# A change to a kernel

A Trainium2 kernel in Tile for eight cores. Each change is traced through the code before it is run; then its result is given, and at the end why.

## The inputs

From the reference program:

~~~python
kernel_name = 'mk_adaln_d1_jaxref_r4_6be65d'
~~~

The reference program's inputs, by name, type and shape, before any split over the cores:

~~~text
L0_attn_x: bfloat16 [2, 2048, 256]
L0_attn_Wq: bfloat16 [256, 256]
L0_attn_Wk: bfloat16 [256, 256]
L0_attn_Wv: bfloat16 [256, 256]
L0_attn_Wo: bfloat16 [256, 256]
L0_ffn_w1s: bfloat16 [256, 1024]
L0_ffn_w2s: bfloat16 [256, 1024]
L0_ffn_w3s: bfloat16 [1024, 256]
L0_ffn_W1: bfloat16 [8, 256, 1024]
L0_ffn_W2: bfloat16 [8, 256, 1024]
L0_ffn_W3: bfloat16 [8, 1024, 256]
L0_ffn_Wg: bfloat16 [256, 8]
L0_c: bfloat16 [2, 256]
L0_wmod: bfloat16 [256, 1536]
~~~

## The kernel

This version passes the check below.

~~~python
import numpy as np
import concourse.bass as bass
from concourse import mybir
from concourse.libnrt import PhysicalAddress, get_dma_mask_from_physical, logical_to_physical_core_id
F32 = mybir.dt.float32
F32R = mybir.dt.float32r
BF = mybir.dt.bfloat16
I32 = mybir.dt.int32
AF = mybir.ActivationFunctionType
OP = mybir.AluOpType
AX = mybir.AxisListType
PSUM = bass.MemoryType.PSUM
C = 64
NE = 8
WB = 6
NWARM = 8
SHIFT = 43.0
CAP = SHIFT + 70.0
def input_shard_spec():
    return {"L0_c": ("core_a", None)}
def kernel(tc, ins, outs):
    nc = tc.nc
    V, A, G, T, SY = nc.vector, nc.scalar, nc.gpsimd, nc.tensor, nc.sync
    mm = T.matmul
    x_d = ins["L0_attn_x"][:, :, :].rearrange("b s d -> (b s) d")
    out_d = outs[0][:, :, :].rearrange("b s d -> (b s) d")
    pid = nc.partition_id()
    with (
        tc.tile_pool(name="const", bufs=1) as cp,
        tc.tile_pool(name="wts", bufs=1) as wp,
        tc.tile_pool(name="work", bufs=1) as kp,
        tc.tile_pool(name="ps", bufs=1, space=PSUM) as pp,
        tc.tile_pool(name="tmp", bufs=2) as at,
    ):
        def bank(i, shape, dtype=F32):
            return pp.tile(shape, dtype, name=f"b{i}", tag=f"b{i}", bufs=1)
        rot = {"m": 0, "s": 0}
        def mbank(shape, dtype=F32):
            rot["m"] += 1
            return bank(6 + rot["m"] % 2, shape, dtype)
        def sbank(shape, dtype=F32, n=4):
            rot["s"] += 1
            return bank((0, 1, 2, 3, 5)[rot["s"] % n], shape, dtype)
        ak_cm = tc.tile_pool(name="akeep", bufs=1)
        ak = ak_cm.__enter__()
        xt = kp.tile([128, 5, 256], BF, name="xt")
        halo = ((pid * 4 + 31) % 32) * 128
        cT = cp.tile([128, 2], BF, name="cT")
        wmod = ak.tile([128, 2, 1536], BF, name="wmod")
        wmod_d = ins["L0_wmod"][:, :].rearrange("(k p) d -> p k d", p=128)
        flag = cp.tile([128, 1], F32, name="flag")
        wg = cp.tile([128, 2, 8], BF, name="wg")
        wnat = {n: ak.tile([128, 2, 256], BF, name="nat" + n) for n in ("Wq", "Wk", "Wv", "Wo")}
        flag_t = nc.inline_tensor(np.repeat(np.array([[0.0], [1], [1], [1], [0], [1], [1], [1]], np.float32), 128, 1))
        def load_w(eng, n):
            eng.dma_start(wnat[n][:], ins["L0_attn_" + n][:, :].rearrange("(k p) d -> p k d", p=128))
        x_own = x_d[bass.ds(pid * 512, 512), :].rearrange("(n p) d -> p n d", p=128)
        A.dma_start(cT[:], ins["L0_c"][:, :].rearrange("o (k p) -> p (o k)", p=128))
        SY.dma_start(xt[:, 0, :], x_d[bass.ds(halo, 128), :])
        SY.dma_start(xt[:, 1, :], x_own[:, 0, :])
        A.dma_start(wmod[:, :, 0:512], wmod_d[:, :, 0:512])
        load_w(SY, "Wk")
        load_w(SY, "Wq")
        SY.dma_start(xt[:, 2:5, :], x_own[:, 1:4, :])
        load_w(SY, "Wv")
        SY.dma_start(flag[:], flag_t[bass.ds(pid, 1), :].rearrange("a p -> p a"))
        load_w(SY, "Wo")
        SY.dma_start(wmod[:, :, 512:1536], wmod_d[:, :, 512:1536])
        SY.dma_start(wg[:], ins["L0_ffn_Wg"][:, :].rearrange("(k p) e -> p k e", p=128))
        w1, w2, w3 = [], [], []
        def load_ffn(e, pool):
            w1.append(pool.tile([128, 2, 1024], BF, name=f"w1_{e}"))
            w2.append(pool.tile([128, 2, 1024], BF, name=f"w2_{e}"))
            w3.append(pool.tile([128, 8, 256], BF, name=f"w3_{e}"))
            if e == 0:
                a, b, c = ins["L0_ffn_w1s"][:, :], ins["L0_ffn_w2s"][:, :], ins["L0_ffn_w3s"][:, :]
            else:
                a, b, c = (ins["L0_ffn_" + n][e - 1, :, :] for n in ("W1", "W2", "W3"))
            SY.dma_start(w1[e][:], a.rearrange("(k p) n -> p k n", p=128))
            SY.dma_start(w2[e][:], b.rearrange("(k p) n -> p k n", p=128))
            SY.dma_start(w3[e][:], c.rearrange("(k p) n -> p k n", p=128))
        ET = mybir.EngineType
        manual = tc.manual_schedule(engines={ET.PE, ET.Activation, ET.DVE, ET.Pool})
        manual.__enter__()
        ones = cp.tile([128, 128], F32, name="ones")
        V.memset(ones[:], 1.0)
        warm = cp.tile([128, 1], F32, name="warm")
        A.activation(warm[:], ones[:, 0:1], AF.Exp)
        wsrc = cp.tile([128, 512], BF, name="wsrc")
        V.memset(wsrc[:], 0.0)
        identb = cp.tile([128, 128], BF, name="identb")
        G.affine_select(identb[:], ones[:], [[1, 128]], OP.is_equal, 0.0, base=0, channel_multiplier=-1)
        identf = cp.tile([128, 128], F32, name="identf")
        G.affine_select(identf[:], ones[:], [[1, 128]], OP.is_equal, 0.0, base=0, channel_multiplier=-1)
        pio = cp.tile([128, 2], I32, name="pio")
        G.iota(pio[:], [[0, 2]], base=0, channel_multiplier=1)
        V.tensor_scalar(pio[:], pio[:], 4, 1, OP.logical_shift_right, OP.bitwise_and)
        eo = cp.tile([128, 2], F32, name="eo")
        V.tensor_copy(eo[:, 1:2], pio[:, 1:2])
        V.tensor_scalar(eo[:, 0:1], pio[:, 0:1], -1.0, 1.0, OP.mult, OP.add)
        nhalf = cp.tile([128, 5], F32, name="nhalf")
        G.memset(nhalf[:], -0.5)
        maskU = cp.tile([128, 2, 128], mybir.dt.int8, name="maskU")
        G.affine_select(maskU[:], ones[:].unsqueeze(1).to_broadcast([128, 2, 128]), [[0, 2], [-1, 128]], OP.is_gt, 0.0, base=0, channel_multiplier=1)
        gbc = kp.tile([128, 2, 256], F32, name="gbc")
        x2 = kp.tile([128, 4, 256], F32, name="x2")
        h2n = kp.tile([128, 4, 256], BF, name="h2n")
        h2Th = kp.tile([128, 2, 512], BF, name="h2Th")
        oh = kp.tile([128, 4, 8], BF, name="oh")
        S = kp.tile([128, 4, NE * C], BF, name="S")
        outt = kp.tile([128, 4, 256], BF, name="outt")
        slot = kp.tile([128, 4], F32, name="slot")
        posv = kp.tile([128, 4], F32, name="posv")
        rc = kp.tile([128, 4, 16], F32, name="rc")
        acts = kp.tile([128, 2, 8, 256], BF, name="acts")
        V1 = ak.tile([128, 5, 16, 32], F32, name="V1")
        Dv = ak.tile([128, 4, 16, 32], F32, name="Dv")
        q_eo = ak.tile([128, 2, 4, 2, 128], F32, name="q_eo")
        kT = ak.tile([128, 2, 640], F32, name="kT")
        wps = bank(4, [128, 512])
        for _ in range(NWARM):
            mm(wps[:], wsrc[:, 0:128], wsrc[:], start=True, stop=True)
        Ub = cp.tile([128, 128], BF, name="Ub")
        G.affine_select(Ub[:], ones[:], [[1, 128]], OP.is_gt, 0.0, base=0, channel_multiplier=-1)
        onesb = cp.tile([128, 128], BF, name="onesb")
        G.memset(onesb[:], 1.0)
        iotap = cp.tile([128, NE // 2], F32, name="iotap")
        G.iota(iotap[:], [[128, NE // 2]], base=0, channel_multiplier=1, allow_small_or_imprecise_dtypes=True)
        iota8 = cp.tile([128, NE], F32, name="iota8")
        G.iota(iota8[:], [[1, NE]], base=0, channel_multiplier=0, allow_small_or_imprecise_dtypes=True)
        iotar = cp.tile([128, NE * C], F32, name="iotar")
        G.iota(iotar[:], [[1, NE * C]], base=0, channel_multiplier=0, allow_small_or_imprecise_dtypes=True)
        G.memset(Dv[:, 1:4, :, 16:32], 0.0)
        G.memset(V1[:, 1:5, :, 16:32], 1.0)
        def filler(n, i):
            wps = bank(i, [128, 512])
            for _ in range(n):
                mm(wps[:], wsrc[:, 0:128], wsrc[:], start=True, stop=True)
        st = ak.tile([128, 5, 6], F32, name="st")
        mv = ak.tile([128, 5, 2], F32, name="mv")
        rs = ak.tile([128, 5], F32, name="rs")
        xn = ak.tile([128, 5, 256], F32, name="xn")
        def stats(i):
            V.bn_stats(st[:, i, :], xt[:, i, :])
            V.bn_aggr(mv[:, i, :], st[:, i, :])
        def rstd(lo, hi):
            V.tensor_scalar(rs[:, lo:hi], mv[:, lo:hi, 1], 1e-5, None, OP.add)
            G.tensor_tensor(rs[:, lo:hi], rs[:, lo:hi], nhalf[:, lo:hi], OP.pow)
        def norm(lo, hi):
            for i in range(lo, hi):
                V.tensor_scalar(xn[:, i, :], xt[:, i, :], mv[:, i, 0:1], rs[:, i : i + 1], OP.subtract, OP.mult)
        cf = cp.tile([128, 2], F32, name="cf")
        ce = cp.tile([128, 2], F32, name="ce")
        sc = cp.tile([128, 2], F32, name="sc")
        s3 = cp.tile([128, 2, 3], BF, name="s3")
        sr = cp.tile([128, 2], F32, name="sr")
        V.tensor_scalar(cf[:], cT[:], -80.0, None, OP.max)
        A.activation(ce[:], cf[:], AF.Exp, scale=-1.0)
        V.tensor_scalar(ce[:], ce[:], 1.0, None, OP.add)
        V.reciprocal(ce[:], ce[:])
        V.bn_stats(st[:, 0, :], xt[:, 0, :])
        V.tensor_tensor(sc[:], cf[:], ce[:], OP.mult)
        V.bn_aggr(mv[:, 0, :], st[:, 0, :])
        V.tensor_copy(s3[:, :, 0], sc[:])
        V.bn_stats(st[:, 1, :], xt[:, 1, :])
        V.tensor_tensor(sr[:], sc[:], s3[:, :, 0], OP.subtract)
        V.bn_aggr(mv[:, 1, :], st[:, 1, :])
        V.tensor_copy(s3[:, :, 1], sr[:])
        rstd(0, 2)
        V.tensor_tensor(sr[:], sr[:], s3[:, :, 1], OP.subtract)
        V.tensor_copy(s3[:, :, 2], sr[:])
        mod12 = kp.tile([128, 12], F32, name="mod12")
        def mods(m0, m1, mps):
            for m in range(m0, m1):
                for fh in range(2):
                    for kh in range(2):
                        mm(mps[:, 2 * (m - m0) + fh, :], wmod[:, kh, m * 256 + fh * 128 : m * 256 + fh * 128 + 128], s3[:, kh, :], start=kh == 0, stop=kh == 1)
            V.tensor_reduce(mod12[:, 2 * m0 : 2 * m1], mps[:], AX.X, OP.add)
        SA, CA, SB, CB = ((lambda k, m=m: mod12[:, 2 * m + k : 2 * m + k + 1]) for m in (0, 1, 3, 4))
        WT = {}
        def wtrans(n, wps):
            nat = wnat[n]
            for kh in range(2):
                for o2 in range(2):
                    T.transpose(wps[:, kh, o2 * 128 : o2 * 128 + 128], nat[:, o2, kh * 128 : kh * 128 + 128], identb[:])
            WT[n] = kp.tile([128, 2, 256], BF, name="T" + n)
            A.copy(WT[n][:], wps[:])
        hl = {}
        def hT_mm(lo, hi, hps):
            for kh in range(2):
                for i in range(lo, hi):
                    T.transpose(hps[kh][:, (i - lo) * 128 : (i - lo) * 128 + 128], xn[:, i, kh * 128 : kh * 128 + 128], identf[:])
        def hT_ev(lo, hi, hps):
            n = (hi - lo) * 128
            hf = ak.tile([128, 2, n], F32, name="hf", tag="hf", bufs=2)
            hh = ak.tile([128, 2, n], BF, name="hh", tag="hh", bufs=2)
            hlo = ak.tile([128, 2, n], BF, name="hlo", tag="hlo", bufs=2)
            A.activation(hf[:, 0], hps[0], AF.Identity, bias=SA(0), scale=CA(0))
            V.tensor_scalar(hf[:, 1], hps[1], CA(1), SA(1), OP.mult, OP.add)
            G.tensor_copy(hh[:, 0], hf[:, 0])
            A.copy(hh[:, 1], hf[:, 1])
            V.tensor_tensor(hlo[:, 0], hf[:, 0], hh[:, 0], OP.subtract)
            V.tensor_tensor(hlo[:, 1], hf[:, 1], hh[:, 1], OP.subtract)
            hl[lo] = [(0, hh[:, 0]), (1, hh[:, 1]), (0, hlo[:, 0]), (1, hlo[:, 1])]
        def kq_mm(lo, hi, t, ps):
            for a, nm in enumerate(("Wk", "Wq")):
                for z, (kh, w) in enumerate(hl[lo]):
                    mm(ps[a], WT[nm][:, kh, t * 128 : t * 128 + 128], w, start=z == 0, stop=z == 3)
        def kq_ev(lo, hi, t, ps):
            c0 = max(lo, 1)
            psv = ps[1][:, (c0 - lo) * 128 :].rearrange("p (c q) -> p c q", q=128)
            V.tensor_scalar(q_eo[:, t, c0 - 1 : hi - 1, 1, :], psv, eo[:, 1:2], None, OP.mult)
            A.copy(kT[:, t, lo * 128 : hi * 128], ps[0])
            A.activation(q_eo[:, t, c0 - 1 : hi - 1, 0, :], psv, AF.Copy, scale=eo[:, 0:1])
        def v_mm(lo, hi, ps):
            for i in range(lo, hi):
                for z, (kh, w) in enumerate(hl[lo]):
                    mm(ps[:, i - lo, :], w[:, (i - lo) * 128 : (i - lo) * 128 + 128], WT["Wv"][:, kh, :], start=z == 0, stop=z == 3)
        def v_ev(lo, hi, ps, part=2):
            for i in range(lo, hi):
                if part == 1:
                    if i:
                        (V if i % 2 else G).tensor_tensor(Dv[:, i - 1, :, 0:16], V1[:, i, :, 0:16], V1[:, i - 1, :, 0:16], OP.subtract)
                    continue
                psv = ps[:, i - lo, :].rearrange("p (h d) -> p h d", d=16)
                if i == 0:
                    A.activation(V1[:, 0, :, 0:16], psv, AF.Copy, scale=flag[:, 0:1])
                else:
                    A.copy(V1[:, i, :, 0:16], psv)
                    if part == 2:
                        (V if i % 2 else G).tensor_tensor(Dv[:, i - 1, :, 0:16], V1[:, i, :, 0:16], V1[:, i - 1, :, 0:16], OP.subtract)
        OTs, P_, Sc, ch = {}, {}, {}, {}
        order = (0, 1, 2, 3, 4)
        def scores(g):
            c, t = divmod(g, 2)
            Sb = Sc[g] = [bank(order[(4 * g + j) % 5], [128, 2, 2, 128]) for j in range(4)]
            for w in range(2):
                for j in range(4):
                    r = slice(32 * j, 32 * j + 32)
                    mm(Sb[j][:, w], kT[r, t, (c + w) * 128 : (c + w) * 128 + 128], q_eo[r, t, c], start=True, stop=True)
        def soft(g, after=None, before_exp=None):
            Sb = Sc.pop(g)
            P_[g] = []
            PP = [[ak.tile([128, 2, 2, 128], F32, name=n, tag=n, bufs=4) for n in ("P", "PL")] for _ in range(2)]
            for j in range(4):
                b = Sb[j]
                V.copy_predicated(b[:, 1], maskU[:], b[:, 0])
                A.activation(PP[j // 2][0][:, j % 2], b[:, 1], AF.Relu, bias=CAP, scale=-0.25)
                if j == 1 and after:
                    after()
            if before_exp:
                before_exp()
            for P, PL in PP:
                A.activation(P[:], P[:], AF.Exp, bias=CAP - SHIFT, scale=-1.0)
                G.affine_select(PL[:], P[:], [[0, 2], [0, 2], [1, 128]], OP.is_ge, 0.0, base=0, channel_multiplier=-1)
                P_[g].append((P, PL))
        def pv(g):
            c, t = divmod(g, 2)
            if t == 0:
                OTs[c] = bank(5, [128, 4, 128])
            OT = OTs[c]
            for par in range(2):
                for z in range(2):
                    for j in range(4):
                        h = 8 * t + 2 * j + par
                        P = P_[g][j // 2][z]
                        mm(OT[32 * j : 32 * j + 32, 2 * t + par, :], (V1, Dv)[z][:, c, h, :], P[:, j % 2, par, :], start=z == 0, stop=z == 1, tile_position=(0, 32 * j), skip_group_check=True)
        def stA1(c):
            o32 = ch[c, "o32"] = at.tile([128, 4, 128], F32, name="o32", tag="o32", bufs=2)
            A.copy(o32[:], OTs[c][:])
        def stA2(c):
            oT = ch[c, "oT"] = mbank([128, 4, 4, 32])
            for u in range(4):
                T.transpose(oT[:, u], ch[c, "o32"][:, u, :], identf[:])
        def stA3(c):
            oT = ch[c, "oT"]
            V.tensor_scalar(rc[:, c, :].rearrange("p (u j) -> p u j", u=4), oT[:, :, :, 16], 1e-35, None, OP.max)
            V.reciprocal(rc[:, c, :], rc[:, c, :])
            on = ch[c, "on"] = at.tile([128, 16, 16], F32, name="on", tag="on", bufs=2)
            V.tensor_tensor(on[:], oT[:].rearrange("p u j d -> p (u j) d")[:, :, 0:16], rc[:, c, :].unsqueeze(2).to_broadcast([128, 16, 16]), OP.mult)
        def stA4(c):
            oTT = ch[c, "oTT"] = mbank([128, 2, 128])
            for k in range(2):
                T.transpose(oTT[:, k, :], ch[c, "on"][:].rearrange("p h d -> p (h d)")[:, k * 128 : k * 128 + 128], identf[:])
        def stB1(c):
            onh = at.tile([128, 2, 128], BF, name="onh", tag="onh", bufs=2)
            onl = at.tile([128, 2, 128], BF, name="onl", tag="onl", bufs=2)
            A.copy(onh[:], ch[c, "oTT"][:])
            V.tensor_tensor(onl[:], ch[c, "oTT"][:], onh[:], OP.subtract)
            ch[c, "ohl"] = (onh, onl)
        def stB2(c):
            xp = ch[c, "xp"] = mbank([128, 256])
            for z in range(4):
                mm(xp[:], ch[c, "ohl"][z // 2][:, z % 2, :], WT["Wo"][:, z % 2, :], start=z == 0, stop=z == 3)
        def stB3(c):
            xg = at.tile([128, 256], F32, name="xg", tag="xg", bufs=2)
            V.tensor_tensor(xg[:], ch[c, "xp"][:], gbc[:, 0, :], OP.mult)
            G.tensor_tensor(x2[:, c, :], xg[:], xt[:, c + 1, :], OP.add)
        def stB4(c):
            st2 = at.tile([128, 6], F32, name="st2", tag="st2", bufs=2)
            mv2 = ch[c, "mv2"] = at.tile([128, 2], F32, name="mv2", tag="mv2", bufs=2)
            r2 = ch[c, "r2"] = at.tile([128, 1], F32, name="r2", tag="r2", bufs=2)
            V.bn_stats(st2[:], x2[:, c, :])
            V.bn_aggr(mv2[:], st2[:])
            V.tensor_scalar(r2[:], mv2[:, 1:2], 1e-5, None, OP.add)
            G.tensor_tensor(r2[:], r2[:], nhalf[:, 0:1], OP.pow)
        def stC1(c):
            hn = ch[c, "hn"] = at.tile([128, 256], F32, name="hn", tag="hn", bufs=2)
            V.tensor_scalar(hn[:], x2[:, c, :], ch[c, "mv2"][:, 0:1], ch[c, "r2"][:, 0:1], OP.subtract, OP.mult)
            G.tensor_copy(h2n[:, c, :], hn[:])
        def stC2(c):
            tps = ch[c, "tps"] = mbank([128, 2, 128])
            for kh in range(2):
                T.transpose(tps[:, kh, :], ch[c, "hn"][:, kh * 128 : kh * 128 + 128], identf[:])
        def stC3(c):
            hnT = ch[c, "hnT"] = at.tile([128, 2, 128], F32, name="hnT", tag="hnT", bufs=2)
            tps = ch[c, "tps"]
            A.copy(hnT[:], tps[:])
            cs = slice(c * 128, c * 128 + 128)
            for kh in range(2):
                A.activation(h2Th[:, kh, cs], tps[:, kh, :], AF.Identity, bias=SB(kh), scale=CB(kh))
        def stC4(c):
            lg = ch[c, "lg"] = mbank([128, 8])
            for kh in range(2):
                mm(lg[:], ch[c, "hnT"][:, kh, :], wgc[:, kh, :], start=kh == 0, stop=kh == 1)
        def stC5(c):
            lgs = ch[c, "lgs"] = at.tile([128, 8], F32, name="lgs", tag="lgs", bufs=4)
            V.tensor_tensor(lgs[:], ch[c, "lg"][:], lgb[:], OP.add)
        def stD1(c):
            lgs = ch[c, "lgs"]
            mx = at.tile([128, 8], F32, name="mx", tag="mx", bufs=2)
            mi = at.tile([128, 8], mybir.dt.uint32, name="mi", tag="mi", bufs=2)
            V.max(mx[:], lgs[:])
            V.max_index(mi[:], mx[:], lgs[:])
            mf = ch[c, "mf"] = at.tile([128, 1], F32, name="mf", tag="mf", bufs=2)
            V.tensor_copy(mf[:], mi[:, 0:1])
            V.tensor_scalar(oh[:, c, :], iota8[:], mf[:, 0:1], None, OP.is_equal)
        def stD2(c):
            pos = ch[c, "pos"] = mbank([128, 8])
            for c2 in range(c - c % 2, c + 1):
                mm(pos[:], Ub[:] if c2 == c else onesb[:], oh[:, c2, :], start=c2 % 2 == 0, stop=c2 == c)
        def stD3(c):
            pj = at.tile([128, 8], F32, name="pj", tag="pj", bufs=2)
            V.scalar_tensor_tensor(pj[:], ch[c, "pos"][:], 0.0, oh[:, c, :], OP.add, OP.mult, accum_out=posv[:, c : c + 1])
            V.scalar_tensor_tensor(slot[:, c : c + 1], ch[c, "mf"][:], float(C), posv[:, c : c + 1], OP.mult, OP.add)
        def buildS(c):
            V.tensor_scalar(S[:, c, :], iotar[:], slot[:, c : c + 1], None, OP.is_equal)
        w3g = kp.tile([128, 8, 256], BF, name="w3g")
        def scale_w3(lo, hi):
            for i in range(lo, hi):
                G.tensor_tensor(w3g[:, i, :], w3[0][:, i, :], gbc[:, 1, :], OP.mult)
        def steps():
            stA1(1)
            scores(5)
            stB2(0)
            stA2(1)
            soft(5, lambda: stB3(0))
            stA3(1)
            stB4(0)
            pv(4)
            stA4(1)
            scores(6)
            stB1(1)
            stB2(1)
            soft(6, lambda: stB3(1))
            stC1(0)
            stB4(1)
            pv(5)
            stC2(0)
            stA1(2)
            stC3(0)
            scores(7)
            stA2(2)
            soft(7)
            stA3(2)
            pv(6)
            stC4(0)
            stC5(0)
            stC1(1)
            stA4(2)
            stB1(2)
            stC2(1)
            stD1(0)
            scale_w3(0, 4)
            stC3(1)
            pv(7)
            stD2(0)
            stB2(2)
            stC4(1)
            stD3(0)
            buildS(0)
            stB3(2)
            stC5(1)
            stD1(1)
        hpA = [bank(i, [128, 256])[:] for i in range(2)]
        stats(2)
        norm(0, 2)
        wop = ak.tile([128, 2, 256], BF, name="wop")
        for o2 in range(2):
            for k in range(2):
                ks = slice(k * 128, k * 128 + 128)
                G.tensor_copy(wop[:, o2, ks].rearrange("p (r j d) -> p r j d", r=2, j=4), wnat["Wo"][:, o2, ks].rearrange("p (j r d) -> p r j d", j=4, r=2))
        wnat["Wo"] = wop
        mods(0, 2, bank(5, [128, 4, 3]))
        V.tensor_scalar(mod12[:, 2:4], mod12[:, 2:4], 1.0, None, OP.add)
        wtrans("Wk", bank(6, [128, 2, 256], BF))
        wtrans("Wq", bank(7, [128, 2, 256], BF))
        hT_mm(0, 2, hpA)
        stats(3)
        hT_ev(0, 2, hpA)
        wtrans("Wv", bank(6, [128, 2, 256], BF))
        wtrans("Wo", bank(7, [128, 2, 256], BF))
        ps0 = [bank(4, [128, 256])[:], bank(5, [128, 256])[:]]
        kq_mm(0, 2, 0, ps0)
        stats(4)
        rstd(2, 5)
        V.tensor_scalar(V1[:, 0, :, 16:32], ones[:, 0:16].unsqueeze(1).to_broadcast([128, 16, 16]), flag[:, 0:1], None, OP.mult)
        kq_ev(0, 2, 0, ps0)
        ps1 = [bank(6, [128, 256])[:], bank(7, [128, 256])[:]]
        kq_mm(0, 2, 1, ps1)
        scores(0)
        kq_ev(0, 2, 1, ps1)
        norm(2, 4)
        V.tensor_scalar(Dv[:, 0, :, 16:32], V1[:, 0, :, 16:32], -1.0, 1.0, OP.mult, OP.add)
        soft(0)
        psv = bank(7, [128, 2, 256])
        v_mm(0, 2, psv)
        hp = bank(6, [128, 2, 256])
        hpB = [hp[:, k] for k in range(2)]
        hT_mm(2, 4, hpB)
        v_ev(0, 2, psv)
        hT_ev(2, 4, hpB)
        scores(1)
        soft(1)
        pv(0)
        psb0 = bank(6, [128, 2, 256])
        psb0 = [psb0[:, k] for k in range(2)]
        kq_mm(2, 4, 0, psb0)
        kq_ev(2, 4, 0, psb0)
        norm(4, 5)
        psb1 = bank(7, [128, 2, 256])
        psb1 = [psb1[:, k] for k in range(2)]
        kq_mm(2, 4, 1, psb1)
        kq_ev(2, 4, 1, psb1)
        pv(1)
        stA1(0)
        scores(2)
        hp = bank(6, [128, 2, 128])
        hpC = [hp[:, k] for k in range(2)]
        hT_mm(4, 5, hpC)
        psv = bank(7, [128, 2, 256])
        v_mm(2, 4, psv)
        soft(2)
        v_ev(2, 4, psv, 0)
        scores(3)
        def between():
            v_ev(2, 4, psv, 1)
            hT_ev(4, 5, hpC)
        soft(3, before_exp=between)
        pv(2)
        mods(2, 6, bank(7, [128, 8, 3]))
        V.tensor_scalar(mod12[:, 8:10], mod12[:, 8:10], 1.0, None, OP.add)
        gcol = cp.tile([128, 2, 2], F32, name="gcol")
        gneg = cp.tile([128, 2, 2], F32, name="gneg")
        graw = mod12[:].rearrange("p (m k) -> p m k", k=2)[:, 2:6:3, :]
        V.tensor_scalar(gneg[:], graw, -2.0, None, OP.mult)
        V.scalar_tensor_tensor(gneg[:], graw, 2.0, gneg[:], OP.mult, OP.max)
        V.tensor_scalar(gcol[:], graw, 0.0, 0.5, OP.is_ge, OP.subtract)
        V.scalar_tensor_tensor(gcol[:], gneg[:], 0.5, gcol[:], OP.max, OP.mult)
        wgf = cp.tile([128, 2, 8], F32, name="wgf")
        V.tensor_copy(wgf[:], wg[:])
        wgc = cp.tile([128, 2, 8], F32, name="wgc")
        lgb = cp.tile([128, 8], F32, name="lgb")
        for kh in range(2):
            V.tensor_scalar(wgc[:, kh, :], wg[:, kh, :], CB(kh), None, OP.mult)
        psc = bank(6, [128, 2, 2, 128])
        for t in range(2):
            kq_mm(4, 5, t, [psc[:, t, k] for k in range(2)])
        for t in range(2):
            kq_ev(4, 5, t, [psc[:, t, k] for k in range(2)])
        psv = bank(7, [128, 1, 256])
        v_mm(4, 5, psv)
        v_ev(4, 5, psv)
        scores(4)
        gps = bank(6, [128, 2, 2, 128])
        for m in range(2):
            for k in range(2):
                mm(gps[:, m, k, :], gcol[:, m, k : k + 1].to_broadcast([128, 128]), identf[:], start=True, stop=True)
        lgp = bank(7, [128, 8])
        for kh in range(2):
            mm(lgp[:], SB(kh).to_broadcast([128, 128]), wgf[:, kh, :], start=kh == 0, stop=kh == 1)
        soft(4)
        A.copy(gbc[:], gps[:].rearrange("p m k f -> p m (k f)"))
        V.tensor_copy(lgb[:], lgp[:])
        stA2(0)
        stA3(0)
        pv(3)
        stA4(0)
        stB1(0)
        for e in range(WB):
            load_ffn(e, wp)
        steps()
        manual.__exit__(None, None, None)
        manual = tc.manual_schedule(engines={ET.Pool})
        manual.__enter__()
        stA1(3)
        stD2(1)
        stB4(2)
        stD3(1)
        stA2(3)
        buildS(1)
        stA3(3)
        stC1(2)
        scale_w3(4, 8)
        stA4(3)
        stC2(2)
        stB1(3)
        stC3(2)
        stB2(3)
        stB3(3)
        stC4(2)
        stB4(3)
        stC5(2)
        stC1(3)
        stC2(3)
        stC3(3)
        stC4(3)
        stC5(3)
        def route_rest():
            for c in range(2, 4):
                for f in (stD1, stD2, stD3, buildS):
                    f(c)
        ak_cm.__exit__(None, None, None)
        with tc.tile_pool(name="ffn", bufs=1) as fk, tc.tile_pool(name="ffw", bufs=2) as fw, tc.tile_pool(name="exact", bufs=1) as sk:
            for e in range(WB, 9):
                load_ffn(e, fk)
            every = fk.tile([128, 2, 8, 512], BF, name="every")
            acc = {}
            def accs(h, c):
                if (h, c) not in acc:
                    if h == 0:
                        b = bank(4, [128, 2, 256])
                        acc[0, 0], acc[0, 1] = b[:, 0, :], b[:, 1, :]
                    else:
                        acc[1, c] = bank(5 - c, [128, 256])[:]
                return acc[h, c]
            xe, ST, acte = {}, {}, {}
            def geglu(g_ps, u_ps, dst):
                hg = fw.tile([128, 512], BF, name="hg", tag="hg", bufs=3)
                A.activation(hg[:], g_ps, AF.Gelu)
                V.tensor_tensor(dst, hg[:], u_ps, OP.mult)
            def shared(h):
                cs = slice(256 * h, 256 * h + 256)
                for i2 in range(4):
                    gp = sbank([128, 2, 256], n=4 + (h == 0))
                    up = sbank([128, 2, 256], n=4 + (h == 0))
                    for ps, w in ((gp, w1), (up, w2)):
                        for ii in range(2):
                            i = 2 * i2 + ii
                            for kh in range(2):
                                mm(ps[:, ii, :], w[0][:, kh, i * 128 : i * 128 + 128], h2Th[:, kh, cs], start=kh == 0, stop=kh == 1)
                    geglu(gp[:].rearrange("p a b -> p (a b)"), up[:].rearrange("p a b -> p (a b)"), acts[:, h, 2 * i2 : 2 * i2 + 2, :].rearrange("p a b -> p (a b)"))
            begun = set()
            def begins(h, c):
                b = (h, c if h else 0)
                first = b not in begun
                begun.add(b)
                return first
            def shared_down(h, cs=(0, 1)):
                for c in cs:
                    for i in range(8):
                        mm(accs(h, c), acts[:, h, i, c * 128 : c * 128 + 128], w3g[:, i, :], start=begins(h, c), stop=False, skip_group_check=True)
            def dispatch(h):
                x_ = xe[h] = fk.tile([128, 2, NE, C], BF, name=f"xe{h}")
                for kh in range(2):
                    gx = sbank([128, NE, C], n=4 + (h == 0))
                    for c in range(2):
                        mm(gx[:], h2n[:, 2 * h + c, kh * 128 : kh * 128 + 128], S[:, 2 * h + c, :], start=c == 0, stop=c == 1)
                    V.tensor_scalar(x_[:, kh], gx[:], CB(kh), SB(kh), OP.mult, OP.add)
            def onehotT(h):
                st_ = ST[h] = fk.tile([128, NE // 2, 256], BF, name=f"ST{h}")
                sbc = sbank([128, 256], n=4 + (h == 0))
                for c in range(2):
                    mm(sbc[:, c * 128 : c * 128 + 128], slot[:, 2 * h + c : 2 * h + c + 1].to_broadcast([128, 128]), identf[:], start=True, stop=True)
                sbs = fk.tile([128, 256], F32, name=f"sbs{h}")
                A.copy(sbs[:], sbc[:])
                for pr in range(NE // 2):
                    V.tensor_scalar(st_[:, pr, :], sbs[:], iotap[:, pr : pr + 1], None, OP.is_equal)
            def gate_up(h, e):
                act = acte[h, e] = fw.tile([128, 8, C], BF, name="act", tag="act", bufs=4)
                fl = "p a b -> p (a b)"
                if h == 1 and e == NE - 1:
                    for part in range(2):
                        gu = sbank([128, 8, C], n=4 + (h == 0))
                        for k, w in enumerate((w1, w2)):
                            for ii in range(4):
                                i = 4 * part + ii
                                for kh in range(2):
                                    mm(gu[:, 4 * k + ii, :], w[e + 1][:, kh, i * 128 : i * 128 + 128], xe[h][:, kh, e, :], start=kh == 0, stop=kh == 1)
                        hg = fw.tile([128, 256], BF, name="hgl", tag="hgl", bufs=2)
                        A.activation(hg[:], gu[:, 0:4].rearrange(fl), AF.Gelu)
                        V.tensor_tensor(act[:, 4 * part : 4 * part + 4].rearrange(fl), hg[:], gu[:, 4:8].rearrange(fl), OP.mult)
                    return
                gp = sbank([128, 8, C], n=4 + (h == 0))
                up = sbank([128, 8, C], n=4 + (h == 0))
                for ps, w in ((gp, w1), (up, w2)):
                    for i in range(8):
                        for kh in range(2):
                            mm(ps[:, i, :], w[e + 1][:, kh, i * 128 : i * 128 + 128], xe[h][:, kh, e, :], start=kh == 0, stop=kh == 1)
                fl = "p a b -> p (a b)"
                geglu(gp[:].rearrange(fl), up[:].rearrange(fl), act[:].rearrange(fl))
            def down(h, pr, late=False):
                yp = mbank([128, 256])
                for i in range(8):
                    for k in range(2):
                        e = 2 * pr + k
                        mm(yp[64 * k : 64 * k + 64, :], acte[h, e][:, i, :], w3[e + 1][:, i, :], start=i == 0, stop=i == 7, tile_position=(0, 64 * k), skip_group_check=True)
                y = fw.tile([128, 256], BF, name="y", tag="y", bufs=4)
                V.tensor_tensor(y[:], yp[:], gbc[:, 1, :], OP.mult)
                if late:
                    return y
                combine(h, pr, y)
            def combine(h, pr, y, cs=(0, 1)):
                for c in cs:
                    mm(accs(h, c), ST[h][:, pr, c * 128 : c * 128 + 128], y[:], start=begins(h, c), stop=pr == NE // 2 - 1, skip_group_check=True)
            def finish(h, lo, hi):
                for c in range(lo, hi):
                    V.tensor_tensor(outt[:, 2 * h + c, :], accs(h, c), x2[:, 2 * h + c, :], OP.add)
            outd = out_d.rearrange("(r c p) d -> p r c d", r=8, c=4)
            def exchange(h, cc, parts, groups):
                pieces = [(g, lo, hi) for lo, hi in parts for g in groups]
                first = 0 if h == 0 else 1
                for arm in tc.SwitchCoreId([mybir.EngineType.Pool], n=256):
                    r = arm.logical % 8
                    phys = [logical_to_physical_core_id(arm.logical - r + k, arm.node_id_4) for k in range(8)]
                    masks = [get_dma_mask_from_physical(p, phys[0]) for p in phys]
                    to = PhysicalAddress.from_phys(phys[0])
                    for n, ((r0, r1), lo, hi) in enumerate(pieces):
                        if r0 <= r < r1:
                            cc.remote_dma(
                                every[:, h, r, lo * 256 : hi * 256],
                                outt[:, 2 * h + lo : 2 * h + hi, :].rearrange("p c d -> p (c d)"),
                                remote_sem=cc.sems[first + n],
                                pid=to.pnc,
                                routing_id=to.rid,
                                dma_engine_mask=masks[r],
                            )
                    if r == 0:
                        if h == 0:
                            cc.wait_entry_barrier(synchronizes=[every[:]])
                        for n, ((r0, r1), lo, hi) in enumerate(pieces):
                            count = sum(bin(m).count("1") for m in masks[r0:r1])
                            cc.wait_inc(cc.sems[first + n], count, acquire=[every[:, h, r0:r1, lo * 256 : hi * 256]])
                for lo, hi in parts:
                    for c in range(lo, hi):
                        SY.dma_start(outd[:, 0, 2 * h + c, :], outt[:, 2 * h + c, :])
                for (r0, r1), lo, hi in pieces:
                    for c in range(lo, hi):
                        SY.dma_start(outd[:, r0:r1, 2 * h + c, :], every[:, h, r0:r1, c * 256 : (c + 1) * 256])
            shared(0)
            dispatch(0)
            onehotT(0)
            G.memset(every[:].bitcast(F32), 0.0)
            manual.__exit__(None, None, None)
            lim = cp.tile([128, 3], F32, name="lim")
            bad = cp.tile([128, 3], F32, name="bad")
            badb = cp.tile([128, 1], BF, name="badb")
            badi = cp.tile([1, 1], I32, name="badi")
            def check():
                V.tensor_reduce(lim[:, 0:1], rc[:].rearrange("p c h -> p (c h)"), AX.X, OP.max)
                V.tensor_reduce(lim[:, 1:2], rc[:].rearrange("p c h -> p (c h)"), AX.X, OP.min)
                V.tensor_reduce(lim[:, 2:3], posv[:], AX.X, OP.max)
                V.tensor_scalar(bad[:, 0:1], lim[:, 0:1], 1e31, None, OP.is_gt)
                V.scalar_tensor_tensor(bad[:, 1:2], lim[:, 1:2], 1e-30, bad[:, 0:1], OP.is_lt, OP.max)
                V.scalar_tensor_tensor(badb[:], lim[:, 2:3], C - 0.5, bad[:, 1:2], OP.is_gt, OP.max)
                bp = mbank([1, 1])
                mm(bp[:], badb[:], onesb[:, 0:1], start=True, stop=True)
                V.tensor_copy(badi[:], bp[:])
            def f32t(name, *shape):
                return sk.tile([128, *shape], F32, name=name)
            def exact():
                ds = bass.ds
                spare = acts[:].rearrange("p h i t -> p (h i t)").bitcast(F32)
                kS = spare[:, 0:1280].rearrange("p (t n) -> p t n", t=2)
                qS = [w[8][:].rearrange("p k n -> p (k n)").bitcast(F32)[:, 0:640] for w in (w1, w2)]
                vS = f32t("vS", 5, 16, 16)
                xs = f32t("xs", 256)
                spare3 = w3[8][:].rearrange("p i f -> p (i f)").bitcast(F32)
                hs, sm = (spare3[:, 256 * k : 256 * k + 256].rearrange("p (w n) -> p w n", w=2) for k in range(2))
                hb = sk.tile([128, 2, 2, 128], BF, name="hb")
                a6, a2, a1 = f32t("a6", 6), f32t("a2", 2), f32t("a1", 1)
                def layernorm():
                    V.bn_stats(a6[:], xs[:])
                    V.bn_aggr(a2[:], a6[:])
                    V.tensor_scalar(a1[:], a2[:, 1:2], 1e-5, None, OP.add)
                    G.tensor_tensor(a1[:], a1[:], nhalf[:, 0:1], OP.pow)
                    V.tensor_scalar(xs[:], xs[:], a2[:, 0:1], a1[:, 0:1], OP.subtract, OP.mult)
                def transposed(src, i):
                    ps = bank(i, [128, 2, 128])
                    for k in range(2):
                        T.transpose(ps[:, k, :], src[:, k * 128 : k * 128 + 128], identf[:])
                    return ps
                def split():
                    A.copy(hb[:, 0], hs)
                    V.tensor_tensor(hb[:, 1], hs, hb[:, 0], OP.subtract)
                with tc.For_i(0, 5) as i:
                    V.tensor_copy(xs[:].unsqueeze(1), xt[:, ds(i, 1), :])
                    layernorm()
                    ps = transposed(xs, 0)
                    for k in range(2):
                        A.activation(hs[:, k, :], ps[:, k, :], AF.Identity, bias=SA(k), scale=CA(k))
                    split()
                    for b, nm, dst in ((1, "Wk", [kS[:, t] for t in range(2)]), (2, "Wq", qS)):
                        ps = bank(b, [128, 2, 128])
                        for t in range(2):
                            for z in range(4):
                                mm(ps[:, t, :], WT[nm][:, z % 2, t * 128 : t * 128 + 128], hb[:, z // 2, z % 2, :], start=z == 0, stop=z == 3)
                            V.tensor_copy(dst[t][:, ds(i * 128, 128)], ps[:, t, :])
                    ps = bank(3, [128, 1, 16, 16])
                    for z in range(4):
                        mm(ps[:].rearrange("p o h d -> p (o h d)"), hb[:, z // 2, z % 2, :], WT["Wv"][:, z % 2, :], start=z == 0, stop=z == 3)
                    V.tensor_copy(vS[:, ds(i, 1), :, :], ps[:])
                hmi = sk.tile([128, 1], I32, name="hmi")
                G.iota(hmi[:], [[0, 1]], base=0, channel_multiplier=1)
                V.tensor_scalar(hmi[:], hmi[:], 4, None, OP.logical_shift_right)
                V.tensor_copy(a1[:], hmi[:])
                hm = f32t("hm", 2, 16)
                V.memset(hm[:], 0.0)
                for t in range(2):
                    V.tensor_scalar(hm[:, t, 8 * t : 8 * t + 8], iota8[:], a1[:, 0:1], None, OP.is_equal)
                band, bandc = (spare[:, 1280 + 256 * k : 1536 + 256 * k].rearrange("p (w n) -> p w n", w=2) for k in range(2))
                G.memset(band, 0.0)
                G.affine_select(band[:, 0], band[:, 0], [[1, 128]], OP.is_gt, -1e30, base=0, channel_multiplier=-1)
                G.affine_select(band[:, 1], band[:, 1], [[-1, 128]], OP.is_ge, -1e30, base=0, channel_multiplier=1)
                first = f32t("first", 4)
                V.memset(first[:], 0.0)
                V.tensor_scalar(first[:, 0:1], flag[:], 1.0, 1e30, OP.subtract, OP.mult)
                qm, pT, oP, ys, hg = spare3[:, 512:768].rearrange("p (t n) -> p t n", t=2), hs, xs, xs, hb[:].rearrange("p a b c -> p (a b c)")
                o = spare[:, 1792:2048].rearrange("p (h d) -> p h d", h=16)
                nm_, den = f32t("nm", 1), f32t("den", 1)
                ohS, l8 = f32t("ohS", 4, 1 + NE), f32t("l8", NE)
                m8 = f32t("m8", 8)
                i8 = sk.tile([128, 8], mybir.dt.uint32, name="i8")
                with tc.For_i(0, 4) as c:
                    V.tensor_copy(bandc[:, 1], band[:, 1])
                    V.tensor_tensor(bandc[:, 0], band[:, 0], first[:, ds(c, 1)].to_broadcast([128, 128]), OP.add)
                    with tc.For_i(0, 16) as h:
                        for t in range(2):
                            V.tensor_tensor(qm[:, t, :], qS[t][:, ds(c * 128 + 128, 128)], hm[:, t, ds(h, 1)].to_broadcast([128, 128]), OP.mult)
                        ps = bank(0, [128, 256])
                        for t in range(2):
                            mm(ps[:], qm[:, t, :], kS[:, t, ds(c * 128, 256)], start=t == 0, stop=t == 1)
                        sv = sm.rearrange("p a b -> p (a b)")
                        V.scalar_tensor_tensor(sv, ps[:], 0.25, bandc.rearrange("p a b -> p (a b)"), OP.mult, OP.add)
                        V.tensor_reduce(nm_[:], sv, AX.X, OP.max)
                        V.tensor_scalar(nm_[:], nm_[:], -1.0, None, OP.mult)
                        A.activation(sv, sv, AF.Exp, bias=nm_[:, 0:1], scale=1.0, accum_out=den[:])
                        tp = bank(1, [128, 2, 128])
                        for w in range(2):
                            T.transpose(tp[:, w, :], sm[:, w, :], identf[:])
                        V.tensor_copy(pT, tp[:])
                        op = bank(2, [128, 1, 16])
                        for w in range(2):
                            mm(op[:, 0, :], pT[:, w, :], vS[:, ds(c + w, 1), ds(h, 1), :].rearrange("p a b d -> p (a b d)"), start=w == 0, stop=w == 1)
                        V.reciprocal(den[:], den[:])
                        V.tensor_scalar(o[:, ds(h, 1), :], op[:], den[:, 0:1], None, OP.mult)
                    for t in range(2):
                        V.tensor_copy(
                            oP[:, t * 128 : t * 128 + 128].rearrange("p (r j d) -> p r j d", r=2, j=4),
                            o[:, 8 * t : 8 * t + 8, :].rearrange("p (j r) d -> p r j d", r=2),
                        )
                    ps = transposed(oP, 0)
                    V.tensor_copy(hs, ps[:])
                    split()
                    ps = bank(1, [128, 256])
                    for z in range(4):
                        mm(ps[:], hb[:, z // 2, z % 2, :], WT["Wo"][:, z % 2, :], start=z == 0, stop=z == 3)
                    V.tensor_tensor(xs[:], ps[:], gbc[:, 0, :], OP.mult)
                    V.tensor_tensor(xs[:].unsqueeze(1), xs[:].unsqueeze(1), xt[:, ds(c + 1, 1), :], OP.add)
                    V.tensor_copy(x2[:, ds(c, 1), :], xs[:].unsqueeze(1))
                    layernorm()
                    ps = transposed(xs, 2)
                    V.tensor_copy(hs, ps[:])
                    for k in range(2):
                        V.tensor_scalar(h2Th[:, k, ds(c * 128, 128)], hs[:, k, :], CB(k), SB(k), OP.mult, OP.add)
                    ps = bank(3, [128, NE])
                    for k in range(2):
                        mm(ps[:], hs[:, k, :], wgc[:, k, :], start=k == 0, stop=k == 1)
                    V.tensor_tensor(l8[:], ps[:], lgb[:], OP.add)
                    V.max(m8[:], l8[:])
                    V.max_index(i8[:], m8[:], l8[:])
                    V.tensor_copy(a1[:], i8[:, 0:1])
                    V.tensor_scalar(ohS[:, ds(c, 1), 1:9].rearrange("p a e -> p (a e)"), iota8[:], a1[:, 0:1], None, OP.is_equal)
                sw1, sw2, sw3 = w1[8], w2[8], w3[8]
                mine = f32t("mine", 4, 1)
                V.memset(ohS[:, :, 0:1], 1.0)
                SY.dma_start(sw1[:], ins["L0_ffn_w1s"][:, :].rearrange("(k p) n -> p k n", p=128))
                SY.dma_start(sw2[:], ins["L0_ffn_w2s"][:, :].rearrange("(k p) n -> p k n", p=128))
                SY.dma_start(sw3[:], ins["L0_ffn_w3s"][:, :].rearrange("(k p) n -> p k n", p=128))
                with tc.For_i(0, 1 + NE) as e:
                    with tc.If(e > 0):
                        x_ = nc.s_assert_within(e - 1, 0, NE - 1, skip_runtime_bounds_check_because="e is 1 to 8 here")
                        for t_, n in ((sw1, "W1"), (sw2, "W2"), (sw3, "W3")):
                            SY.dma_start(t_[:], ins["L0_ffn_" + n][ds(x_, 1), :, :].rearrange("o (k p) n -> p (o k) n", p=128))
                    V.tensor_copy(mine[:], ohS[:, :, ds(e, 1)])
                    with tc.For_i(0, 8) as i:
                        gp, up = bank(0, [128, 512]), bank(1, [128, 512])
                        for ps, w in ((gp, sw1), (up, sw2)):
                            for k in range(2):
                                mm(ps[:], w[:, k, ds(i * 128, 128)], h2Th[:, k, :], start=k == 0, stop=k == 1)
                        A.activation(hg, gp[:], AF.Gelu)
                        V.tensor_tensor(hg, hg, up[:], OP.mult)
                        for c in range(4):
                            yp = bank(2 + c % 2, [128, 256])
                            mm(yp[:], hg[:, c * 128 : c * 128 + 128], sw3[:, ds(i, 1), :].rearrange("p a f -> p (a f)"), start=True, stop=True)
                            V.scalar_tensor_tensor(ys[:], yp[:], mine[:, c, :], gbc[:, 1, :], OP.mult, OP.mult)
                            V.tensor_tensor(x2[:, c, :], x2[:, c, :], ys[:], OP.add)
                for c in range(2):
                    mm(accs(0, c), wsrc[:, 0:128], wsrc[:, 0:256], start=c == 0, stop=c == 1, skip_group_check=True)
                G.memset(ST[0][:], 0.0)
                G.memset(h2Th[:, :, 256:512], 0.0)
                V.memset(slot[:, 2:4], -1.0)
                V.memset(S[:, 2:4, :], 0.0)
            gate_up(0, 0)
            gate_up(0, 1)
            route_rest()
            check()
            shared_down(0)
            for e in range(2, 6):
                gate_up(0, e)
                if e % 2:
                    down(0, e // 2 - 1)
            tc.mark_branch_hint_location("exact", hint=0, engines={ET.PE, ET.Activation, ET.DVE, ET.Pool})
            gate_up(0, 6)
            gate_up(0, 7)
            rv = nc.values_load(badi[:], min_val=0, max_val=128, skip_runtime_bounds_check_because="a count of at most 128")
            with tc.If(rv > 0, label="exact"):
                exact()
            with tc.collective(replica_groups=[list(range(8))], shared_outs=[every[:]], sems=5) as cc:
                for h in range(2):
                    y_late = []
                    for e in range(0, NE if h else 0):
                        gate_up(h, e)
                        if h and e == 1:
                            shared_down(1, (1,))
                        if e > 1 and e % 2:
                            y_late.append(down(h, e // 2 - 1, late=e >= NE - 3))
                    if h == 0:
                        down(0, 2)
                    if h == 0:
                        shared(1)
                        dispatch(1)
                        onehotT(1)
                    y3 = down(h, NE // 2 - 1, late=True)
                    if h == 1:
                        y_late.append(y3)
                        for pr, c in ((1, 0), (2, 0), (1, 1), (3, 0), (2, 1), (3, 1)):
                            combine(1, pr, y_late[pr], (c,))
                    else:
                        combine(h, NE // 2 - 1, y3)
                    finish(h, 0, 1)
                    finish(h, 1, 2)
                    if h == 0:
                        shared_down(1, (0,))
                    exchange(h, cc, *((((0, 1), (1, 2)), ((1, 4), (4, 8))) if h else (((0, 2),), ((1, 8),))))
~~~

## The check

Each version is built for the chip and then run in the instruction-level simulator with its race detector on. The run must end, and the outputs must be finite and agree with the reference within bounds. A version can fail by a data race, a semaphore race, a deadlock, NaN or inf, wrong values, a read of memory that it has not written, or a refusal by the build. The simulator fills memory that was never written with NaN and refuses most reads of bytes that still belong to an earlier tile. Tile gives a tile its slot at its first write; tiles of one tag take their slots in the order in which the code first writes them, while other ready work may be reordered; a deadlock over slots is found when the kernel is built.

## Change 1, to the kernel above

~~~diff
--- before.py
+++ after.py
@@ -372,17 +372,18 @@
             scores(7)
             stA2(2)
             soft(7)
+            stC1(1)
             stA3(2)
             pv(6)
+            stC2(1)
             stC4(0)
             stC5(0)
-            stC1(1)
             stA4(2)
             stB1(2)
-            stC2(1)
             stD1(0)
             scale_w3(0, 4)
             stC3(1)
+            A.activation(warm[:], ones[:, 0:1], AF.Gelu)
             pv(7)
             stD2(0)
             stB2(2)
~~~

### Trace

1. Hunk, in order.
 - `stC1(1)` moves up to directly after `soft(7)`: it touches `hn` (tag `hn`, two slots), `h2n[:, 1]`, and reads `x2[:, 1]`, `mv2`, `r2`.
 - `stC2(1)` moves up to between `pv(6)` and `stC4(0)`: it calls `mbank`, so the b6/b7 rotation of its neighbours changes.
 - The old `stC1(1)` and `stC2(1)` are removed, while `stC3(1)` stays after `scale_w3(0, 4)`.
 - `A.activation(warm[:], ones[:, 0:1], AF.Gelu)` is added before `pv(7)`.

2. `stC1(1)`: are its inputs written by then? `x2[:, 1]` comes from `soft(6, lambda: stB3(1))`, and `mv2`/`r2` from `stB4(1)`, both earlier in `steps()`. The `hn` tag has two slots: `hn(0)` holds one and `hn(1)` takes the other. `hn(0)` was last read by `stC2(0)`. On DVE it now sits ahead of `stA3(2)`, which needs `oT(2)`; neither needs the other's data. This move is sound by itself.

3. The added ACTIVATE. `ones` was filled by the first `V.memset`, and `warm` is `[128, 1]` F32 in pool `cp`, already written once on the same engine. Both operands are SBUF and nothing later reads `warm`. The Trainium skill says the compiler back end puts a table load before each activation that needs one, so a set switch costs time and leaves values alone. No fault arises here.

4. Rotation. `mbank` does `rot["m"] += 1` and returns `bank(6 + rot["m"] % 2, ...)`. Its first caller is `stA2(0)`. Counting in call order of the new code:
 - 1 `stA2(0)` b7; 2 `stA4(0)` b6; 3 `stB2(0)` b7; 4 `stA2(1)` b6.
 - 5 `stA4(1)` b7; 6 `stB2(1)` b6; 7 `stC2(0)` b7; 8 `stA2(2)` b6.
 - 9 `stC2(1)` b7; 10 `stC4(0)` b6; 11 `stA4(2)` b7.
 - 12 `stD2(0)` b6; 13 `stB2(2)` b7; 14 `stC4(1)` b6.

 In the old order 9 was `stC4(0)` b7, 10 `stA4(2)` b6 and 11 `stC2(1)` b7.

5. Each tag has `bufs=1`, so each first write needs the former tile's last reader to be done.
 - Call 9, `tps(1)` in b7: the former tile is `tps(0)`, last read by the activations of `stC3(0)`, placed before `scores(7)`. It is free.
 - Call 10, `lg(0)` in b6: the former tile is `oT(2)`, last read on DVE in `stA3(2)`, placed earlier. It is free.
 - Call 11, `oTT(2)` in b7: the former tile is `tps(1)`. Where are its readers?

6. The readers of `tps(1)` are in `stC3(1)`: `A.copy(hnT[:], tps[:])` and the two `A.activation(h2Th[:, kh, cs], tps[:, kh, :], ...)`. All are on ScalarE, and they come after `stB1(2)` in the code. So the PE transposes of `stA4(2)` must wait until ScalarE has run `stC3(1)`.

7. Can ScalarE reach `stC3(1)`? Before it in program order stands `stB1(2)`: `A.copy(onh[:], ch[c, "oTT"][:])`, which reads `oTT(2)`. That tile is written by `T.transpose(oTT[:, k, :], ...)` in `stA4(2)`, the very instruction waiting for b7. The cycle is:
 - PE `stA4(2)` waits for the release of `tps(1)`.
 - That release waits for ACT `stC3(1)`.
 - `stC3(1)` sits behind ACT `stB1(2)`.
 - `stB1(2)` waits for PE `stA4(2)`.

8. Could the scheduler lift `stC3(1)` over `stB1(2)`? All of `steps()` lies inside `tc.manual_schedule(engines={ET.PE, ET.Activation, ET.DVE, ET.Pool})`, which exits only after `steps()`. Its body is not printed, but its engine list names Activation and PE, so the written order is taken to hold there. The skill's PSUM page also calls the ScalarE queue strict FIFO, so nothing passes a stalled copy once it is queued. In the old order `stA4(2)` used b6 after `oT(2)`, and no such loop existed.

9. Remaining places. Call 12, `pos(0)` in b6, follows `lg(0)`, which `stC5(0)` reads earlier. Call 13, `xp(2)` in b7, follows `oTT(2)`, read by `stB1(2)`. Call 14 follows `pos(0)`, which is read by `stD3(0)`; `stD3(0)` is written after `stC4(1)` but runs on DVE with no dependence on `stC4(1)`, so it adds no cycle.

10. Weighing. The slot cycle over b7 among `stA4(2)`, `stB1(2)` and `stC3(1)` does not depend on timing, and it is met while slots are allocated at build. No other fault precedes it. The forecast is a deadlock over the PSUM slot b7, found at the build.

Verdict before the run: it deadlocks (chance of passing: 4 in 100).

### Result

The version deadlocked.

~~~text
concourse.bass_interp.DeadlockException: Deadlock detected!
Tile b7_946 (needed by I-947, InstMatmult from kernel.py::284) is waiting for a slot of tag 'b7' (without tag= or offset=, a tile's tag is its name) of pool 'ps' (bufs=1); all of that tag's slots are held by b7_938.
If the tiles on a line above must be live at the same time, raise bufs= for their tag or give some of them another tag.
Core 0, ins I-948, InstMatmult from kernel.py::284 deadlocked waiting for instruction I-947, InstMatmult from kernel.py::284 to start in instruction I-948
Core 0, ins I-951, InstTensorCopy from kernel.py::288 deadlocked waiting for instruction I-947, InstMatmult from kernel.py::284 to complete in instruction I-951
Core 0, ins I-951, InstTensorCopy from kernel.py::288 deadlocked waiting for instruction I-948, InstMatmult from kernel.py::284 to complete in instruction I-951
Core 0, ins I-952, InstTensorTensor from kernel.py::289 deadlocked waiting for instruction I-947, InstMatmult from kernel.py::284 to complete in instruction I-952
Core 0, ins I-952, InstTensorTensor from kernel.py::289 deadlocked waiting for instruction I-951, InstTensorCopy from kernel.py::288 to complete in instruction I-952
Core 0, ins I-952, InstTensorTensor from kernel.py::289 deadlocked waiting for instruction I-948, InstMatmult from kernel.py::284 to complete in instruction I-952
Core 0, ins I-955, InstMax from kernel.py::333 deadlocked waiting for instruction I-952, InstTensorTensor from kernel.py::289 to start in instruction I-955
Core 0, ins I-956, InstMaxIndex from kernel.py::334 deadlocked waiting for instruction I-955, InstMax from kernel.py::333 to complete in instruction I-956
Core 0, ins I-958, InstTensorCopy from kernel.py::336 deadlocked waiting for instruction I-956, InstMaxIndex from kernel.py::334 to complete in instruction I-958
Core 0, ins I-959, InstTensorScalarPtr from kernel.py::337 deadlocked waiting for instruction I-958, InstTen
~~~

## Trying a fix

Step 7 found it: `b7_946` is `oTT(2)`, first written by I-947 of `stA4(2)`; holder `b7_938` is `tps(1)`; I-951 is the copy of `stB1(2)`. The moved `stC2(1)` needs `stC3(1)` ahead of `stB1(2)` on ScalarE; moving it before `stA4(2)` keeps the hoist and adds no bank.

~~~diff
--- before.py
+++ after.py
@@ -379,9 +379,9 @@
             stC4(0)
             stC5(0)
+            stC3(1)
             stA4(2)
             stB1(2)
             stD1(0)
             scale_w3(0, 4)
-            stC3(1)
             A.activation(warm[:], ones[:, 0:1], AF.Gelu)
             pv(7)
~~~

`stC3(1)` needs only `tps(1)`, ready modulation columns and the second `hnT` slot, so ScalarE can free b7 before `stA4(2)`. It calls no `mbank`, so the rotation stays. The next users of b6 and b7 find their former readers on engines not waiting for them: `stD3(0)` frees `pos(0)` on DVE without `stC4(1)`. The added Gelu writes only `warm`. A later fault hidden by the build stop remains possible but unlikely. Chance of passing: 93 in 100.

The patched version passed the check.

The pass bears out that moving `stC3(1)` ahead of `stA4(2)` cures the fault, without a run on a chip. The call counts and banks stay the same, and both hoists and the Gelu activation remain. The patch gives up a little freedom: `stA4(2)` and the ScalarE copy of `stB1(2)` now wait for `stC3(1)`. Moving `stC2(1)` back below `stB1(2)` would also break the cycle by the code, at the cost of that hoist.

## Why change 1 failed

With `bufs=1`, the first write to a bank needs every reader of its former tile to be able to run without the new tile. The bank comes from `6 + rot["m"] % 2`, so it follows the order of the `mbank` calls. Before the change, `stA4(2)` was call ten on b6, whose former tile `oT` of chunk 2 `stA3(2)` had already read, and `stC2(1)` came after `stB1(2)`.

On a chip. The build stops while the instructions are being ordered, so no program exists and nothing reaches a chip.

The trace in hindsight. The forecast was right, for the right cause. Steps 4 to 7 decided it, and the recount of the calls agrees with them.

Step 8 rested on the unprinted body of `manual_schedule`. The deadlock agrees with its assumption that the written ScalarE order holds: `stC3(1)` was not lifted over `stB1(2)`. The patched version keeps the added Gelu activation and the early `stC1(1)`, which supports steps 2 and 3. It also keeps the early `stC2(1)`, so that hoist was at fault only while the readers of its tile stood behind `stB1(2)`.

To carry over. When a call that takes a rotating one-slot PSUM bank is moved inside a manually ordered section, recount the rotation for the calls after it, and check that the readers of each bank's former tile stand, on their own engine, ahead of anything that needs the new tile.
